# Expert phase: SiLU of the last fixed tile and of each overflow item moved earlier, item bookkeeping moved to the head of the trip, and fixed expert lists loaded in contiguous runs

A Trainium2 kernel in raw Bass, reviewed for correctness before it was run.

## The reference

~~~python
import numpy as np
import jax
import jax.numpy as jnp
def _softmax(x, axis=-1):
    return jax.nn.softmax(x, axis=axis)
def _gelu(x):
    return jax.nn.gelu(x, approximate=True)
def _silu(x):
    return jax.nn.silu(x)
def _sigmoid(x):
    return jax.nn.sigmoid(x)
def _layernorm(x, axis=-1, eps=1e-05):
    m = jnp.mean(x, axis=axis, keepdims=True)
    v = jnp.var(x, axis=axis, keepdims=True)
    return (x - m) / jnp.sqrt(v + eps)
def _scatter_add(tgt, idx, src, axis=0):
    return tgt.at[idx].add(src)
def _segment_sum(src, seg, n):
    return jax.ops.segment_sum(src, seg, n)
kernel_name = 'mk_gps_d1_gnn_r8_c28eea'
def setup_inputs(seed: int=0):
    np.random.seed(seed)
    _w = jnp.asarray
    def _rec_inputs():
        import jax
        import jax.numpy as jnp
        _gk = jax.random.key(seed)
        x = -8.776e-05 + 1 * jax.random.normal(jax.random.fold_in(_gk, 1), (1250, 1024), jnp.float32)
        src = jax.random.randint(jax.random.fold_in(_gk, 2), (40000,), 0, 1250, jnp.int32)
        dst = jax.random.randint(jax.random.fold_in(_gk, 3), (40000,), 0, 1250, jnp.int32)
        _o = jnp.argsort(dst, stable=True)
        src = src[_o]
        dst = dst[_o]
        return (x, src, dst)
    x, src, dst = _rec_inputs()
    def _L0_gnn_setup():
        import math
        import jax, jax.numpy as jnp
        import numpy as np
        N_NODES = 625
        N_EDGES = 20000
        D_IN = 1024
        D_OUT = 1024
        BN_EPS = 1e-05
        def _positional_encoding(n, d):
            pos = jnp.arange(n, dtype=jnp.float32)[:, None]
            div = jnp.exp(jnp.arange(0, d, 2, dtype=jnp.float32) * (-math.log(10000.0) / d))
            ang = pos * div
            pe = jnp.stack([jnp.sin(ang), jnp.cos(ang)], axis=-1).reshape(n, d)
            return pe
        def _gcn_conv(x, W, b, src, dst, dinv):
            xw = x @ W
            norm = (dinv[src] * dinv[dst])[:, None]
            agg = jax.ops.segment_sum(xw[src] * norm, dst, num_segments=x.shape[0])
            agg = agg + xw * (dinv * dinv)[:, None]
            return agg + b
        key = jax.random.key(seed)
        ks = jax.random.split(key, 8)
        x = jax.random.normal(ks[0], (N_NODES, D_IN), dtype=jnp.float32)
        src = jax.random.randint(ks[1], (N_EDGES,), 0, N_NODES, dtype=jnp.int32)
        dst = jax.random.randint(ks[2], (N_EDGES,), 0, N_NODES, dtype=jnp.int32)
        s1 = 1.0 / math.sqrt(D_IN)
        s2 = 1.0 / math.sqrt(D_OUT)
        W1 = jax.random.uniform(ks[3], (D_IN, D_OUT), jnp.float32, -s1, s1)
        b1 = jnp.zeros((D_OUT,), jnp.float32)
        gamma = jnp.ones((D_OUT,), jnp.float32)
        beta = jnp.zeros((D_OUT,), jnp.float32)
        W2 = jax.random.uniform(ks[4], (D_OUT, D_OUT), jnp.float32, -s2, s2)
        b2 = jnp.zeros((D_OUT,), jnp.float32)
        return {'x': x, 'src': src, 'dst': dst, 'W1': W1, 'b1': b1, 'gamma': gamma, 'beta': beta, 'W2': W2, 'b2': b2}
    _L0_gnn_all = _L0_gnn_setup()
    _L0_gnn_in = {k: v for k, v in _L0_gnn_all.items() if k in ('W1', 'b1', 'gamma', 'beta', 'W2', 'b2')}
    del _L0_gnn_all
    def _L0_mix_setup():
        import jax, jax.numpy as jnp
        import numpy as np
        B, S, D = (4, 512, 1024)
        H, DH, F = (16, 64, 256)
        EPS = 1e-08
        key = jax.random.key(seed)
        ks = jax.random.split(key, 7)
        return {'hidden_states': jax.random.normal(ks[0], (B, S, D), dtype=jnp.float32), 'Wq': jax.random.normal(ks[1], (D, D), dtype=jnp.float32) / np.sqrt(D), 'Wk': jax.random.normal(ks[2], (D, D), dtype=jnp.float32) / np.sqrt(D), 'Wv': jax.random.normal(ks[3], (D, D), dtype=jnp.float32) / np.sqrt(D), 'proj': jax.random.normal(ks[4], (DH, F), dtype=jnp.float32) / np.sqrt(DH), 'Wo': jax.random.normal(ks[5], (D, D), dtype=jnp.float32) / np.sqrt(D), 'bo': jnp.zeros((D,), dtype=jnp.float32)}
    _L0_mix_all = _L0_mix_setup()
    _L0_mix_in = {k: v for k, v in _L0_mix_all.items() if k in ('Wq', 'Wk', 'Wv', 'proj', 'Wo', 'bo')}
    del _L0_mix_all
    def _L0_ffn_setup():
        import jax, jax.numpy as jnp
        import numpy as np
        B, T, C = (4, 256, 1024)
        E, F, K = (8, 256, 2)
        key = jax.random.key(seed)
        k0, k1, k2, k3 = jax.random.split(key, 4)
        s = lambda d: 1.0 / np.sqrt(d)
        x = jax.random.normal(k0, (B, T, C), dtype=jnp.float32)
        Wr = jax.random.normal(k1, (E, C), dtype=jnp.float32) * s(C)
        W1 = jax.random.normal(k2, (E, 2 * F, C), dtype=jnp.float32) * s(C)
        W2 = jax.random.normal(k3, (E, C, F), dtype=jnp.float32) * s(F)
        return {'x': x, 'Wr': Wr, 'W1': W1, 'W2': W2}
    _L0_ffn_all = _L0_ffn_setup()
    _L0_ffn_in = {k: v for k, v in _L0_ffn_all.items() if k in ('Wr', 'W1', 'W2')}
    del _L0_ffn_all
    return {'x': x, 'src': src, 'dst': dst, 'L0_gnn_W1': _L0_gnn_in['W1'], 'L0_gnn_b1': _L0_gnn_in['b1'], 'L0_gnn_gamma': _L0_gnn_in['gamma'], 'L0_gnn_beta': _L0_gnn_in['beta'], 'L0_gnn_W2': _L0_gnn_in['W2'], 'L0_gnn_b2': _L0_gnn_in['b2'], 'L0_mix_Wq': _L0_mix_in['Wq'], 'L0_mix_Wk': _L0_mix_in['Wk'], 'L0_mix_Wv': _L0_mix_in['Wv'], 'L0_mix_proj': _L0_mix_in['proj'], 'L0_mix_Wo': _L0_mix_in['Wo'], 'L0_mix_bo': _L0_mix_in['bo'], 'L0_ffn_Wr': _L0_ffn_in['Wr'], 'L0_ffn_W1': _L0_ffn_in['W1'], 'L0_ffn_W2': _L0_ffn_in['W2']}
def reference(x, src, dst, L0_gnn_W1, L0_gnn_b1, L0_gnn_gamma, L0_gnn_beta, L0_gnn_W2, L0_gnn_b2, L0_mix_Wq, L0_mix_Wk, L0_mix_Wv, L0_mix_proj, L0_mix_Wo, L0_mix_bo, L0_ffn_Wr, L0_ffn_W1, L0_ffn_W2):
    import jax
    import jax.numpy as jnp
    def _L0_gnn_ref(x, src, dst, W1, b1, gamma, beta, W2, b2):
        import math
        import jax, jax.numpy as jnp
        import numpy as np
        N_NODES = 625
        N_EDGES = 20000
        D_IN = 1024
        D_OUT = 1024
        BN_EPS = 1e-05
        def _positional_encoding(n, d):
            pos = jnp.arange(n, dtype=jnp.float32)[:, None]
            div = jnp.exp(jnp.arange(0, d, 2, dtype=jnp.float32) * (-math.log(10000.0) / d))
            ang = pos * div
            pe = jnp.stack([jnp.sin(ang), jnp.cos(ang)], axis=-1).reshape(n, d)
            return pe
        def _gcn_conv(x, W, b, src, dst, dinv):
            xw = x @ W
            norm = (dinv[src] * dinv[dst])[:, None]
            agg = jax.ops.segment_sum(xw[src] * norm, dst, num_segments=x.shape[0])
            agg = agg + xw * (dinv * dinv)[:, None]
            return agg + b
        n = x.shape[0]
        x = x + _positional_encoding(n, x.shape[1])
        deg = jax.ops.segment_sum(jnp.ones_like(dst, dtype=x.dtype), dst, num_segments=n) + 1.0
        dinv = deg ** (-0.5)
        h = _gcn_conv(x, W1, b1, src, dst, dinv)
        mu = h.mean(axis=0)
        var = h.var(axis=0)
        h = (h - mu) * jax.lax.rsqrt(var + BN_EPS) * gamma + beta
        h = jax.nn.relu(h)
        h = _gcn_conv(h, W2, b2, src, dst, dinv)
        return jax.nn.relu(h)
    def _L0_mix_ref(hidden_states, Wq, Wk, Wv, proj, Wo, bo):
        import jax, jax.numpy as jnp
        import numpy as np
        B, S, D = (4, 512, 1024)
        H, DH, F = (16, 64, 256)
        EPS = 1e-08
        b, s, _ = hidden_states.shape
        def heads(x):
            return x.reshape(b, s, H, DH).transpose(0, 2, 1, 3)
        q = heads(hidden_states @ Wq)
        k = heads(hidden_states @ Wk)
        v = heads(hidden_states @ Wv)
        q_prime = jax.nn.relu(q @ proj)
        k_prime = jax.nn.relu(k @ proj)
        kv = jnp.einsum('bhsf,bhsd->bhfd', k_prime, v)
        attn = jnp.einsum('bhsf,bhfd->bhsd', q_prime, kv)
        norm = jnp.einsum('bhsf,bhf->bhs', q_prime, k_prime.sum(axis=2))[..., None]
        attn = attn / (norm + EPS)
        attn = attn.transpose(0, 2, 1, 3).reshape(b, s, D)
        return attn @ Wo + bo
    def _L0_ffn_ref(x, Wr, W1, W2):
        import jax, jax.numpy as jnp
        import numpy as np
        B, T, C = (4, 256, 1024)
        E, F, K = (8, 256, 2)
        Bb, Tt, Cc = x.shape
        flat = x.reshape(-1, Cc)
        N = flat.shape[0]
        logits = flat @ Wr.T
        weights, ids = jax.lax.top_k(logits, K)
        weights = jax.nn.softmax(weights, axis=-1)
        rows = jnp.arange(N)[:, None]
        router_weights = jnp.zeros((N, E), dtype=flat.dtype).at[rows, ids].add(weights)
        h = jnp.einsum('nc,efc->nef', flat, W1)
        val, gate = (h[..., :F], h[..., F:])
        act = val * jax.nn.silu(gate)
        expert_outputs = jnp.einsum('nef,ecf->nec', act, W2)
        out = jnp.einsum('nec,ne->nc', expert_outputs, router_weights)
        return out.reshape(Bb, Tt, Cc)
    xn = _layernorm(x, axis=-1)
    x = x + _L0_gnn_ref(xn, src, dst, L0_gnn_W1, L0_gnn_b1, L0_gnn_gamma, L0_gnn_beta, L0_gnn_W2, L0_gnn_b2) + _L0_mix_ref(xn[None], L0_mix_Wq, L0_mix_Wk, L0_mix_Wv, L0_mix_proj, L0_mix_Wo, L0_mix_bo)[0]
    x = x + _L0_ffn_ref(_layernorm(x, axis=-1)[None], L0_ffn_Wr, L0_ffn_W1, L0_ffn_W2)[0]
    return x
_drawn_inputs = setup_inputs
def setup_inputs(seed=0):
    import zlib
    import numpy as np
    out = dict(_drawn_inputs(seed))
    spreads = {'L0_gnn_b1': (0.0, 0.1),
     'L0_gnn_gamma': (1.0, 0.2),
     'L0_gnn_beta': (0.0, 0.1),
     'L0_gnn_b2': (0.0, 0.1),
     'L0_mix_bo': (0.0, 0.1)}
    factors = {}
    for name, (base, spread) in spreads.items():
        noise = np.random.default_rng([zlib.crc32(name.encode()), seed]).standard_normal(out[name].shape)
        drawn = base * np.exp(spread * noise) if base else spread * noise
        out[name] = jnp.asarray(drawn.astype(out[name].dtype))
    for name, factor in factors.items():
        out[name] = (out[name] * factor).astype(out[name].dtype)
    return out
~~~

## The kernel before

This version passed the check below.

Parts that the change does not touch are left out, as marked.

~~~python
from contextlib import ExitStack
import numpy as np
import concourse.bass as bass
from concourse import mybir
F32 = mybir.dt.float32
F32R = mybir.dt.float32r
BF16 = mybir.dt.bfloat16
F16 = mybir.dt.float16
I16 = mybir.dt.int16
I32 = mybir.dt.int32
U32 = mybir.dt.uint32
ALU = mybir.AluOpType
ACT = mybir.ActivationFunctionType
AX = mybir.AxisListType
N, D = 1250, 1024
T = 125
NT = N // T
ROWS = (slice(0, 112), slice(112, T))
LAND = 16 * len(ROWS)
KD = D // 128
CW = 418
NP = 3 * CW
NE = 40000
CH = 125
NCH = NE // CH
GC = 4
NG = NCH // GC
SPAN = 24
KW = NT * SPAN
NPD = 1280
KEY_STEP = 2048
ROUND_OFF = 12582912.0
HEADS, DH, FEAT = 16, 64, 256
PAIRS = HEADS // 2
EXP, FF = 8, 256
BN_EPS, LN_EPS, ATT_EPS = 1e-5, 1e-5, 1e-8
COMBOS = ((0, 0), (0, 1), (1, 0))
# ... lines 38 to 44 left out
SLABS = slab_steps()
SLAB = {k: n for n, k in enumerate(SLABS)}
ROWS_AT = SLAB[("H", 2, 0)]
CHUNKS = ((0, 4), (4, 7), (7, 9), (9, 10))
LAST = len(CHUNKS) - 1
# ... lines 50 to 62 left out
WITHIN = groups_within()
FIRST_LATE = WITHIN[("K", 1)][0]
# ... lines 65 to 71 left out
GROUP_BANK, GROUP_BEFORE = group_banks()
LN_TILES = ((0, 1), (1, 2), (2, 4), (4, 6), (6, 8), (8, 10))
PARTS = {0: (), 2: (5,), 4: (3, 4, 6, 7), 5: (2, 4, 5, 6, 7)}
V_PARTS = {1: (7,), 2: (5, 7), 3: (2, 5, 7)}
NDX = 4
# ... lines 77 to 175 left out
ORDER = steps()
INNER = {("XT", i) for i in range(1, NT)} | {("AT", p, 1) for p in range(PAIRS - 1)}
# ... lines 178 to 180 left out
OTHER = INNER | {("QP", p, 0, 0) for p in range(PAIRS - 1)}
AMID = {(6, 3): ("RT", 0), (7, 3): ("PX", 0), (8, 1): ("RT", 1), (8, 6): ("PX", 1)}
PSUM_KINDS = {"DG", "DT", "Z", "H", "HT", "XT", "V", "K", "Q", "KK", "QP", "AT",
              "O", "OT", "N", "FT", "R", "RT", "PX"}
ACT_KINDS = PSUM_KINDS - {"OT", "PX", "DG", "DT", "Q", "N"} | {"P", "ZP", "KC", "S", "RH", "LNB", "MP", "RP", "QE", "WV", "VL"}
DVE_KINDS = {"ZP", "Z", "P", "XT", "WV", "VL", "K", "QE", "KK", "S", "QP", "RC", "RH", "OT", "N", "DN", "DT",
             "FL", "FT", "RK", "RX", "SL", "MP", "RP"}
def numbered(kinds, order=ORDER):
    return {k: n + 1 for n, k in enumerate(k for k in order if k[0] in kinds)}
FULL = numbered(PSUM_KINDS)
ACTED = numbered(ACT_KINDS)
DVED = numbered(DVE_KINDS)
def places_of():
    place, before, last, turn = {}, {}, {}, 0
    for k in ORDER:
# ... lines 196 to 203 left out
        if k[0] == "OT" or k in OTHER:
            place[k] = 1 - turn
        elif k[0] in ("R", "RT"):
            place[k] = 2 + (k[0] == "RT")
        elif k[0] == "PX":
            place[k] = 3
        else:
            place[k] = turn
            turn = 1 - turn
        before[k] = last.get(place[k])
        last[place[k]] = k
    return place, before
SLOT, BEFORE = places_of()
RT_ = 128
PER = 3
CAP = PER * RT_
LT = -(-N // RT_) + PER
LIST = LT * RT_
DUMMY = EXP * LT
TILES = EXP * PER
MAX_ITEMS = EXP * (LT - PER)
GAP = 1000.0
SLABS_PER = 4
NXG = 6
NY = 4
NFL = 2
def expert_steps():
    o = [("WP", m) for m in range(SLABS_PER)] + [("W2P", 0), ("XE", 0)]
    for n in range(TILES):
        e, i = divmod(n, PER)
        if e + 1 < EXP:
            o += ([("W2P", e + 1)] if i == PER - 1 else
                  [("WP", SLABS_PER * (e + 1) + 2 * i), ("WP", SLABS_PER * (e + 1) + 2 * i + 1)])
        if n >= 2:
            o.append(("OUT", n - 2))
        if n + 1 < TILES:
            o.append(("XE", n + 1))
        if n >= 1:
            o.append(("TR", n - 1))
        o.append(("GV", n))
        if n < TILES - 1:
            o.append(("SM", n))
    return o + [("OUT", TILES - 2)]
STEPS = expert_steps()
R_ACT = numbered({"WP", "W2P", "XE", "SM", "TR", "OUT"}, STEPS)
R_DVE = numbered({"WP", "W2P", "XE", "SM", "TR"}, STEPS)
ORDERED_PE = []
for _n in range(TILES):
    ORDERED_PE += [("XE", _n + 1)] if _n + 1 < TILES else []
    ORDERED_PE += ([("TR", _n - 1)] if _n else []) + [("GV", _n)] + ([("OUT", _n - 1)] if _n else [])
R_FULL = numbered({"XE", "TR", "GV", "OUT"}, [("XE", 0)] + [k for k in ORDERED_PE if k != ("GV", TILES - 1)])
SCATTERED = [len(range(s, TILES - 1, NY)) for s in range(NY)]
def build(nc, x, src_cols, dst_cols, dst_groups, slabs, wv, w1, w2, wr, proj, feat_rows, consts, turns, tie,
          iota, keys, eye, pe, blank, before, list_blank, tokens, expert_at, item_rows, b2_rows, out):
    ctx = ExitStack()
    with ctx:
        sem = lambda name: ctx.enter_context(nc.semaphore(name))
        small = lambda name, shape, dt=F32: ctx.enter_context(nc.sbuf_tensor(name, shape, dt))
        ident = small("ident", [128, 128])
        onesf = small("onesf", [128, 128])
        ones_r = small("ones_r", [128, 128], F32R)
        eps = small("eps", [128, 1])
        rows = small("rows", [128, 5 * KD])
        b1c, gammac, betac, b2c, boc = (rows[:, KD * i:KD * i + KD] for i in range(5))
        wr_p = [small(f"wr_{n}", [128, (KD - 1) * 2 * EXP + 128], F32R) for n in ("hilo", "hi0")]
        bases = small("bases", [128, 2 * NG])
        base_i = small("base_i", [1, NG + 3], I32)
        dinv = small("dinv", [T, NT])
        nw = small("nw", [128, 6 * NT])
# ... lines 273 to 284 left out
        BIG = 2 * KD * NP * 4
# ... lines 286 to 289 left out
        R = BIG + 24576
# ... lines 291 to 326 left out
        XS = R + 50176
# ... lines 328 to 330 left out
        ZT = XS + 30720
# ... lines 332 to 400 left out
        slot = [ctx.enter_context(nc.psum_tensor(f"slot{s}", [128, 1536], F32)) for s in range(2)]
        kvb = ctx.enter_context(nc.psum_tensor("kvb", [128, 512], F32))
        lsb = ctx.enter_context(nc.psum_tensor("lsb", [128, 512], F32))
# ... lines 404 to 408 left out
        xn_d = nc.dram_tensor("xn_d", [N, D], F32, kind="Internal").ap()
        v_d = nc.dram_tensor("v_d", [N, D], F32, kind="Internal").ap()
        h_d = nc.dram_tensor("h_d", [KD, T, NT * 128], F32, kind="Internal").ap()
        adj_d = nc.dram_tensor("adj_d", [T, NPD, NT], F32, kind="Internal").ap()
        mix_d = nc.dram_tensor("mix_d", [N, D], F32, kind="Internal").ap()
        at_d = nc.dram_tensor("at_d", [KD, 2, 128, NP], F32, kind="Internal").ap()
        list_d = nc.dram_tensor("list_d", [EXP * LIST + RT_, 2], F32, kind="Internal").ap()
        flat_d = nc.dram_tensor("flat_d", [N + CAP, D], F32, kind="Internal").ap()
# ... lines 417 to 527 left out
        def cols(ps, rows_=128):
            return ps[:rows_, :].rearrange("p (q c) -> p q c", c=512)[:, :, :CW]
        def blocks(ps, n, w, rows_):
            return ps[:rows_, :n * 128].rearrange("p (j c) -> p j c", c=128)[:, :, :w]
        def qp(q, p, h):
# ... lines 533 to 541 left out
        def _(sp):
# ... lines 543 to 593 left out
            def load_ws(m):
                sp.dma_start(ws_raw[m % SLABS_PER][:, :, :].rearrange("p a c -> p (a c)"), w1[m]
                             ).then_inc(ws_landed[m % SLABS_PER], 16)
            def load_w2(e):
                sp.dma_start(w2_raw[:, :, :].rearrange("p a c -> p (a c)"), w2[e]).then_inc(w2_landed, 16)
            for k in ORDER:
                if k[0] == "LNB":
# ... lines 601 to 698 left out
                    sp.dma_start(expert_no[:, :], expert_at).then_inc(lists_in, 16)
                    sp.dma_start(item_c[:, :], item_rows).then_inc(lists_in, 16)
                elif k[0] == "FL":
                    j = k[1]
                    sp.wait_ge(dve_done, DVED[k])
                    spread(out[T * j:T * j + T, :], acc[j % 2][:, :], acc_stored[j % 2])
                    spread(flat_d[T * j:T * j + T, :],
                           flat[j % NFL][:, :], flat_stored[j % NFL])
                    if j + 2 < NT:
                        load_xm(j + 2)
            sp.wait_ge(psum_full, FULL[("N", NT - 1)])
            for m in range(SLABS_PER):
                load_ws(m)
            load_w2(0)
            sp.wait_ge(routed, 1)
            sp.wait_ge(lists_free, 1)
            list_tiles = list_d.rearrange("(t q) w -> t q w", q=RT_)
            for e in range(EXP):
                sp.dma_start(lists[:, PER * e:PER * e + PER, :],
                             list_tiles[LT * e:LT * e + PER].rearrange("i q w -> q i w")).then_inc(list_landed[min(e, 2)], 16)
            for k in STEPS:
                if k[0] == "WP" and k[1] + SLABS_PER < SLABS_PER * EXP:
                    sp.wait_ge(expert_dve, R_DVE[k])
                    load_ws(k[1] + SLABS_PER)
                elif k[0] == "W2P" and k[1] + 1 < EXP:
                    sp.wait_ge(expert_dve, R_DVE[k])
                    load_w2(k[1] + 1)
            sp.wait_ge(items_ready, 1)
            items = sp.value_load(items_n[0:1, 0:1], min_val=1, max_val=MAX_ITEMS)
            sp.wait_ge(item_made, 1)
            tile = sp.value_load(item_x[0:1, 1:2], min_val=0, max_val=DUMMY)
            sp.dma_start(lists[:, TILES, :], list_tiles[bass.ds(tile, 1), :, :].rearrange("i q w -> (i q) w")
                         ).then_inc(item_list_landed, 16)
            with sp.Fori(0, items) as r:
                sp.wait_ge(item_made, r + 1)
                sp.sem_inc(sp_passed, 1)
                owner = sp.value_load(item_x[0:1, 0:1], min_val=0, max_val=EXP - 1)
                previous = sp.value_load(item_x[0:1, 2:3], min_val=0, max_val=DUMMY)
                sp.sem_inc(item_read, 1)
                for m in range(SLABS_PER):
                    sp.wait_ge(raw_split, r * SLABS_PER + m + 1)
                    sp.sem_inc(sp_passed, 1)
                    sp.dma_start(ws_raw[m][:, :, :].rearrange("p a c -> p (a c)"),
                                 w1[bass.ds(owner * SLABS_PER + m, 1), :, :].rearrange("e p c -> (e p) c")
                                 ).then_inc(ws_landed[m], 16)
                sp.wait_ge(w2_split, r + 1)
                sp.sem_inc(sp_passed, 1)
                sp.dma_start(w2_raw[:, :, :].rearrange("p a c -> p (a c)"),
                             w2[bass.ds(owner, 1), :, :].rearrange("e p c -> (e p) c")).then_inc(w2_landed, 16)
                sp.wait_ge(added[NY - 1], r * 16 + 16 * SCATTERED[NY - 1])
                sp.sem_inc(sp_passed, 1)
                sp.dma_start(lists[:, TILES + 1, :], list_tiles[bass.ds(previous, 1), :, :].rearrange("i q w -> (i q) w")
                             ).then_inc(last_list_landed, 16)
                sp.wait_ge(item_made, r + 2)
# ... lines 753 to 755 left out
                tile = sp.value_load(item_x[0:1, 1:2], min_val=0, max_val=DUMMY)
                sp.dma_start(lists[:, TILES, :], list_tiles[bass.ds(tile, 1), :, :].rearrange("i q w -> (i q) w")
                             ).then_inc(item_list_landed, 16)
            last = sp.value_load(item_x[0:1, 2:3], min_val=0, max_val=DUMMY)
# ... lines 760 to 770 left out
        def _(pool):
# ... lines 772 to 782 left out
            for g in range(NG):
# ... lines 784 to 791 left out
                pool.dma_start(adj_d[:, bass.ds(first, SPAN), :].rearrange("p d j -> p (d j)"), stage[g % 3][:, :],
                               accum_op=ALU.add).then_inc(e_added, 16)
            pool.dma_start(list_d.rearrange("(a b) w -> a (b w)", b=RT_), list_blank).then_inc(list_cleared, 16)
            pool.dma_start(flat_d[N:N + CAP, :], blank).then_inc(blanks_in, 16)
            pool.dma_start(out[N:N + CAP, :], blank).then_inc(blanks_in, 16)
            pool.wait_ge(e_added, 16 * NG)
            pool.sem_inc(x_ended, 1)
# ... lines 799 to 826 left out
            def gather(n):
                if n % PER == 0:
                    e = n // PER
                    pool.wait_ge(list_landed[min(e, 2)], 16 if e < 2 else 16 * (EXP - 2))
                if n >= NXG:
                    pool.wait_ge(expert_full, R_FULL[("XE", n - NXG)])
                pool.sem_inc(pool_passed, 1)
                pool.indirect_dma_start(xg[n % NXG][:, :], None, flat_d, spots_of(n)).then_inc(gathered[n % NXG], 16)
            for n in range(NXG - 1):
                gather(n)
            for n in range(TILES - 1):
                if n + NXG - 1 < TILES:
                    gather(n + NXG - 1)
                if n and n % PER == 0:
                    for q in range(NY):
                        pool.wait_ge(added[q], 16 * len(range(q, n, NY)))
                pool.wait_ge(expert_act, R_ACT[("OUT", n)])
                pool.sem_inc(pool_passed, 1)
                pool.indirect_dma_start(out, spots_of(n), y[n % NY][:, :], None, compute_op=ALU.add
                                        ).then_inc(added[n % NY], 16)
                if n == TILES - 4:
                    pool.wait_ge(item_list_landed, 16)
                    pool.wait_ge(expert_full, R_FULL[("XE", TILES - NXG)])
                    pool.sem_inc(pool_passed, 1)
                    pool.indirect_dma_start(xg[0][:, :], None, flat_d, spots_of(TILES)).then_inc(item_gathered, 16)
            pool.wait_ge(items_ready, 1)
            items = pool.value_load(items_n[0:1, 0:1], min_val=1, max_val=MAX_ITEMS)
            with pool.Fori(0, items) as r:
# ... lines 855 to 864 left out
                pool.sem_inc(pool_passed, 1)
                pool.indirect_dma_start(xg[0][:, :], None, flat_d, spots_of(TILES)).then_inc(item_gathered, 16)
            pool.wait_ge(last_list_landed, items * 16 + 16)
            pool.wait_ge(added[NY - 1], items * 16 + 16 * SCATTERED[NY - 1])
# ... lines 869 to 873 left out
        def _(act):
# ... lines 875 to 882 left out
            for k in ORDER:
# ... lines 884 to 985 left out
                elif kind in ("XT", "FT"):
                    i = k[1]
                    copy(big[0][:, :, T * i:T * i + T], blocks(ps, KD, T, 128)).then_inc(act_done, 1)
                elif kind == "V":
                    i = k[1]
# ... lines 991 to 1068 left out
            def full(k):
                act.wait_ge(expert_full, R_FULL[k])
            for k in STEPS:
                kind, n = k
                if kind == "WP":
                    act.wait_ge(ws_landed[n % SLABS_PER], 16 * (n // SLABS_PER + 1))
                    if n >= 2 * SLABS_PER:
                        full(("GV", PER * (n // SLABS_PER - 1) - 1))
                    copy(ws_p[n % (2 * SLABS_PER)][0][:, :, :], ws_raw[n % SLABS_PER][:, :, :]).then_inc(expert_act, 1)
                elif kind == "W2P":
                    act.wait_ge(w2_landed, 16 * (n + 1))
                    if n >= 2:
                        full(("OUT", PER * (n - 1) - 1))
                    copy(w2_p[n % 2][0][:, :, :], w2_raw[:, :, :]).then_inc(expert_act, 1)
                elif kind == "XE":
                    full(k)
                    copy(xe_p[n % 2][0][:, :, :], blocks(wide[0], KD, RT_, 128)).then_inc(expert_act, 1)
                elif kind == "SM":
                    full(("GV", n))
                    if n:
                        act.wait_ge(expert_dve, R_DVE[("SM", n - 1)])
                    act.activation(sil[:, :], gv[n % 2][:, 0:FF], ACT.Silu).then_inc(expert_act, 1)
                elif kind == "TR":
                    full(k)
                    copy(a_p[n % 2][0][:, :, :].rearrange("p f c -> p (f c)"), turned[n % 2]).then_inc(expert_act, 1)
                elif kind == "OUT":
                    full(k)
                    if n >= NY:
                        act.wait_ge(added[n % NY], 16 * (n // NY))
                    ins = copy(y[n % NY][:, :], wide[1][:RT_, :], scale=lists[:, n, 1:2])
                    if n == TILES - 2:
                        ins.then_inc(tail_y, 1)
                        act.wait_ge(tail_y, 1)
                        act.sem_inc(expert_act, 1)
                    else:
                        ins.then_inc(expert_act, 1)
            def silu_tail(turn, tr_full):
                act.wait_ge(tail_gv, turn)
                act.wait_ge(expert_dve, R_DVE[("SM", TILES - 2)])
                act.activation(sil[:, :], gv[1][:, 0:FF], ACT.Silu).then_inc(tail_act, 1)
                act.wait_ge(tail_full, tr_full)
                copy(a_p[1][0][:, :, :].rearrange("p f c -> p (f c)"), turned[1]).then_inc(tail_act, 1)
            def out_tail(out_full, listed_, scattered):
                act.wait_ge(tail_full, out_full)
                act.wait_ge(last_list_landed, listed_)
                act.wait_ge(added[NY - 1], scattered)
                copy(y[NY - 1][:, :], wide[1][:RT_, :], scale=lists[:, TILES + 1, 1:2]).then_inc(tail_y, 1)
            act.wait_ge(items_ready, 1)
            items = act.value_load(items_n[0:1, 0:1], min_val=1, max_val=MAX_ITEMS)
            with act.Fori(0, items) as r:
                silu_tail(r + 1, r * 3 + 2)
                copy(xe_p[0][0][:, :, :], blocks(wide[0], KD, RT_, 128)).then_inc(tail_act, 1)
                for m in range(SLABS_PER):
                    if m == 2:
                        out_tail(r * 3 + 3, r * 16 + 16, r * 16 + 16 * SCATTERED[NY - 1])
                    act.wait_ge(ws_landed[m], r * 16 + 16 * (EXP + 1))
                    copy(ws_p[m][0][:, :, :], ws_raw[m][:, :, :]).then_inc(tail_act, 1)
                act.wait_ge(w2_landed, r * 16 + 16 * (EXP + 1))
                copy(w2_p[1][0][:, :, :], w2_raw[:, :, :]).then_inc(tail_act, 1)
            silu_tail(items + 1, items * 3 + 1)
            out_tail(items * 3 + 2, items * 16 + 16, items * 16 + 16 * SCATTERED[NY - 1])
        @block.vector
        def _(dve):
            links = [0]
            def link(ins):
                links[0] += 1
                ins.then_inc(chain, 1)
                dve.wait_ge(chain, links[0])
            def tt(o, a, b, op):
                return dve.tensor_tensor(o, a, b, op)
            def ts(o, a, s1, op0, s2=None, op1=None):
                return dve.tensor_scalar(o, a, s1, s2, op0, op1) if op1 is not None else \
                    dve.tensor_scalar(o, a, s1, None, op0)
            def newton(res, v, root, n, rows_, tmp):
                a, b = tmp[:rows_, 0:n], tmp[:rows_, n:2 * n]
                link(dve.reciprocal(a, root))
                link(tt(b, a, a, ALU.mult))
                link(tt(b, b, v, ALU.mult))
                link(ts(b, b, -0.5, ALU.mult, 1.5, ALU.add))
                return tt(res, a, b, ALU.mult)
            def find_bases():
                dve.wait_ge(edges_in, 16)
                link(dve.tensor_copy(grp_f[:, :], grp_i[:, :]))
                dve.tensor_reduce(gmm[:, 0:1], grp_f[:, :], AX.X, ALU.min)
                link(dve.tensor_reduce(gmm[:, 1:2], grp_f[:, :], AX.X, ALU.max))
                dve.wait_ge(ident_in, 16)
                ts(mins[:, 0:NG], ident[:NG, :NG], gmm[:, 0:1], ALU.mult)
                ts(mins[:, NG:2 * NG], ident[:NG, :NG], gmm[:, 1:2], ALU.mult).then_inc(mins_ready, 1)
            def find_keys():
# ... lines 1158 to 1171 left out
                tt(key_rel[:, :].rearrange("p (g c) -> p g c", c=GC), key[:, :].rearrange("p (g c) -> p g c", c=GC),
                   bases[:T, 0:NG].unsqueeze(2).to_broadcast([T, NG, GC]), ALU.subtract).then_inc(keys_ready, 1)
                dve.wait_ge(keys_ready, 1)
            def count_items():
# ... lines 1176 to 1224 left out
            for k in ORDER:
# ... lines 1226 to 1253 left out
                elif kind == "WR":
                    dve.wait_ge(wr_hi, 2)
                    w3 = wr_p[0][:, 0:KD * 2 * EXP].rearrange("p (k e) -> p k e", e=2 * EXP)
                    tt(w3[:, :, EXP:], wr_raw[:, :].rearrange("p (k e) -> p k e", e=EXP),
                       w3[:, :, 0:EXP].bitcast(F32), ALU.subtract).then_inc(wr_lo, 1)
                elif kind == "EO":
                    g = k[1]
# ... lines 1261 to 1329 left out
                elif kind == "P":
                    n = k[1]
                    dve.wait_ge(act_done, ACTED[k])
                    if n >= ROWS_AT + 2:
                        hi, lo = rows_p[n - ROWS_AT]
                        tt(lo, slab_raw[n % 2][:, :], hi.bitcast(F32), ALU.subtract).then_inc(dve_done, 1)
                        continue
                    tt(slab_p[n % 2][1][:, :, :].rearrange("p k c -> p (k c)"), slab_raw[n % 2][:, :],
                       slab_p[n % 2][0][:, :, :].bitcast(F32).rearrange("p k c -> p (k c)"), ALU.subtract
                       ).then_inc(dve_done, 1)
                elif kind == "H":
# ... lines 1341 to 1354 left out
                    link(tt(nw[:, 4:5], bmv[:, 0:1], bsc[:, 0:1], ALU.mult))
                    tt(bsc[:, 1:2], betac[:, f:f + 1], nw[:, 4:5], ALU.subtract).then_inc(bn_affine, 1)
                elif kind in ("XT", "FT"):
                    i = k[1]
                    dve.wait_ge(act_done, ACTED[k])
                    tt(big[1][:, :, T * i:T * i + T], blocks(ps, KD, T, 128),
                       big[0][:, :, T * i:T * i + T].bitcast(F32), ALU.subtract).then_inc(dve_done, 1)
                elif kind == "WV":
                    hi, lo = wv_p[k[1]]
                    dve.wait_ge(act_done, ACTED[k])
                    tt(lo, wv_raw[k[1]][:, :], hi.bitcast(F32), ALU.subtract).then_inc(dve_done, 1)
                elif kind == "VL":
                    dve.wait_ge(act_done, ACTED[k])
                    tt(v_cols(v_p[1][:, :, :]), v_cols(v_raw[:, :, :]),
                       v_cols(v_p[0][:, :, :].bitcast(F32)), ALU.subtract).then_inc(dve_done, 1)
                elif kind in ("K", "QE"):
                    parts = k_s if kind == "K" else q_s
# ... lines 1372 to 1413 left out
                elif kind == "RH":
# ... lines 1415 to 1418 left out
                    hi, lo = (att_p[q][:, :] if p < PAIRS - 1 else big[q][:, p, :] for q in range(2))
                    tt(lo, num[:, :], hi.bitcast(F32), ALU.subtract).then_inc(dve_done, 1)
                elif kind == "OT":
                    f = k[1]
                    dve.wait_ge(psum_full, u)
                    if f == 1:
                        dve.tensor_copy(mix_half[0][:, :, :], blocks(ps, NT, 128, T)[:, :NT // 2])
                        dve.tensor_copy(mix_half[1][:, :, :], blocks(ps, NT, 128, T)[:, NT // 2:]).then_inc(dve_done, 1)
                        continue
                    if 1 < f < KD - 1:
                        dve.wait_ge(mix_stored[0], LAND * (f - 1))
                    dve.tensor_copy(mixn[f // (KD - 1)][:, :, :], blocks(ps, NT, 128, T)).then_inc(dve_done, 1)
                elif k == ("N", NT - 1):
                    i = k[1]
# ... lines 1433 to 1484 left out
                elif kind in ("RK", "RW", "RX", "SL"):
# ... lines 1486 to 1507 left out
                    elif kind == "RW":
# ... lines 1509 to 1514 left out
                        link(dve.tensor_reduce(m2, rt, AX.X, ALU.add))
                        tt(df, m2, m1, ALU.subtract).then_inc(exp_in, 1)
                        ts(hot[:, a:b, 0, :], rk, 0.0, ALU.is_equal)
                        if c < LAST:
# ... lines 1519 to 1573 left out
            for k in STEPS:
                kind, n = k
                if kind == "WP":
                    hi, lo = ws_p[n % (2 * SLABS_PER)]
                    acted(k)
                    ins = tt(lo[:, :, :], ws_raw[n % SLABS_PER][:, :, :], hi[:, :, :].bitcast(F32), ALU.subtract)
                    if n >= SLABS_PER * (EXP - 1):
                        ins.then_inc(raw_split, 1)
                        dve.wait_ge(raw_split, n - SLABS_PER * (EXP - 1) + 1)
                        dve.sem_inc(expert_dve, 1)
                    else:
                        ins.then_inc(expert_dve, 1)
                elif kind == "W2P":
                    hi, lo = w2_p[n % 2]
                    acted(k)
                    ins = tt(lo[:, :, :], w2_raw[:, :, :], hi[:, :, :].bitcast(F32), ALU.subtract)
                    if n == EXP - 1:
                        ins.then_inc(w2_split, 1)
                        dve.wait_ge(w2_split, 1)
                        dve.sem_inc(expert_dve, 1)
                    else:
                        ins.then_inc(expert_dve, 1)
                elif kind == "XE":
                    hi, lo = xe_p[n % 2]
                    acted(k)
                    ins = tt(lo[:, :, :], blocks(wide[0], KD, RT_, 128), hi[:, :, :].bitcast(F32), ALU.subtract)
                    if n == TILES - 1:
                        ins.then_inc(tail_xe, 1)
                        dve.wait_ge(tail_xe, 1)
                        dve.sem_inc(expert_dve, 1)
                    else:
                        ins.then_inc(expert_dve, 1)
                elif kind == "SM":
                    acted(k)
                    if n >= 2:
                        dve.wait_ge(expert_full, R_FULL[("TR", n - 2)])
                    tt(act_t[n % 2][:, :], gv[n % 2][:, FF:2 * FF], sil[:, :], ALU.mult).then_inc(expert_dve, 1)
                elif kind == "TR":
                    hi, lo = a_p[n % 2]
                    acted(k)
                    tt(lo[:, :, :].rearrange("p f c -> p (f c)"), turned[n % 2],
                       hi[:, :, :].bitcast(F32).rearrange("p f c -> p (f c)"), ALU.subtract).then_inc(expert_dve, 1)
            def act_tail(turn):
                dve.wait_ge(tail_act, turn * 8 + 1)
                tt(act_t[1][:, :], gv[1][:, FF:2 * FF], sil[:, :], ALU.mult).then_inc(tail_low, 1)
                dve.wait_ge(tail_act, turn * 8 + 2)
                tt(a_p[1][1][:, :, :].rearrange("p f c -> p (f c)"), turned[1],
                   a_p[1][0][:, :, :].bitcast(F32).rearrange("p f c -> p (f c)"), ALU.subtract).then_inc(tail_low, 1)
            items = dve.value_load(items_n[0:1, 0:1], min_val=1, max_val=MAX_ITEMS)
            with dve.Fori(0, items) as r:
                act_tail(r)
                dve.wait_ge(tail_act, r * 8 + 3)
                tt(xe_p[0][1][:, :, :], blocks(wide[0], KD, RT_, 128), xe_p[0][0][:, :, :].bitcast(F32), ALU.subtract
                   ).then_inc(tail_xe, 1)
                for m in range(SLABS_PER):
                    dve.wait_ge(tail_act, r * 8 + m + 4)
                    tt(ws_p[m][1][:, :, :], ws_raw[m][:, :, :], ws_p[m][0][:, :, :].bitcast(F32), ALU.subtract
                       ).then_inc(raw_split, 1)
                dve.wait_ge(tail_act, r * 8 + 8)
                tt(w2_p[1][1][:, :, :], w2_raw[:, :, :], w2_p[1][0][:, :, :].bitcast(F32), ALU.subtract
                   ).then_inc(w2_split, 1)
                dve.wait_ge(item_read, r + 1)
                item_link(ts(item_x[:, 2:3], first, GAP, ALU.add), r)
                next_item(r)
                dve.sem_inc(item_made, 1)
            act_tail(items)
        @block.tensor
        def _(ten):
            def free_slot(k):
                before = BEFORE[k]
                if before:
                    if before[0] == "H" and before[1] == 1:
                        ten.wait_ge(h_biased, before[2] + 1)
                    elif before[0] == "DG":
                        ten.wait_ge(deg_ready, 1)
                    elif before[0] == "Q":
                        ten.wait_ge(dve_done, DVED[("QE", before[1], 1)])
                    elif before[0] == "AT" and before[2] == 0:
                        ten.wait_ge(act_done, ACTED[before])
                        ten.wait_ge(nrm_low, before[1] + 1)
                    elif before[0] == "PX":
                        ten.wait_ge(dve_done, DVED[("SL", before[1])])
                    elif before[0] in LAST_READER_DVE:
                        if before[0] == "Z":
# ... lines 1658 to 1995 left out
            def dved(k):
                ten.wait_ge(expert_dve, R_DVE[k])
            def rows_turned(src):
                for j in range(KD):
                    mm = ten.transpose(wide[0][:, 128 * j:128 * j + RT_], src[:, 128 * j:128 * j + 128], ident[:, :])
                return mm
            def act_turned(s_):
                for f in range(2):
                    mm = ten.transpose(turned[s_][:, RT_ * f:RT_ * f + RT_], act_t[s_][:, 128 * f:128 * f + 128], ident[:, :])
                return mm
            def out_product(s_, w_):
                for f in range(2):
                    for c, (a, b) in enumerate(COMBOS):
                        for q in range(2):
                            mm = ten.matmul(wide[1][:RT_, 512 * q:512 * q + 512], a_p[s_][a][:, f, :],
                                            w_[b][:, f, 512 * q:512 * q + 512],
                                            start=(f == 0 and c == 0), stop=(f == 1 and c == 2))
                return mm
            def gate_value_part(s_, xe, w_, kt):
                for c, (a, b) in enumerate(COMBOS):
                    mm = ten.matmul(gv[s_][:RT_, :], xe[a][:, kt, :], w_[b][:, kt % 2, :],
                                    start=(kt == 0 and c == 0), stop=(kt == KD - 1 and c == 2))
                return mm
            def expert_rows(n):
                ten.wait_ge(gathered[n % NXG], 16 * (n // NXG + 1))
                if n:
                    dved(("XE", n - 1))
                rows_turned(xg[n % NXG]).then_inc(expert_full, 1)
            expert_rows(0)
            for n in range(TILES):
                e = n // PER
                dved(("XE", n))
                for kt in range(KD):
                    m = SLABS_PER * e + kt // 2
                    if n % PER == 0 and kt % 2 == 0:
                        dved(("WP", m))
                    mm = gate_value_part(n % 2, xe_p[n % 2], ws_p[m % (2 * SLABS_PER)], kt)
                    if kt == 1 and n + 1 < TILES:
                        expert_rows(n + 1)
                    if kt == 3 and n:
                        dved(("SM", n - 1))
                        act_turned((n - 1) % 2).then_inc(expert_full, 1)
                mm.then_inc(expert_full if n < TILES - 1 else tail_gv, 1)
                if n:
                    dved(("TR", n - 1))
                    dved(("W2P", (n - 1) // PER))
                    if n >= 2:
                        ten.wait_ge(expert_act, R_ACT[("OUT", n - 2)])
                    out_product((n - 1) % 2, w2_p[(n - 1) // PER % 2]).then_inc(expert_full, 1)
            def finish(turn):
                ten.wait_ge(tail_low, turn * 2 + 1)
                act_turned(1).then_inc(tail_full, 1)
                ten.wait_ge(tail_low, turn * 2 + 2)
                ten.wait_ge(w2_split, turn + 1)
                ten.wait_ge(tail_y, turn + 1)
                out_product(1, w2_p[1]).then_inc(tail_full, 1)
            ten.wait_ge(items_ready, 1)
            items = ten.value_load(items_n[0:1, 0:1], min_val=1, max_val=MAX_ITEMS)
            with ten.Fori(0, items) as r:
                ten.wait_ge(item_gathered, r * 16 + 16)
                ten.wait_ge(tail_xe, r + 1)
                rows_turned(xg[0]).then_inc(tail_full, 1)
                finish(r)
                ten.wait_ge(tail_xe, r + 2)
                for kt in range(KD):
                    if kt % 2 == 0:
                        ten.wait_ge(raw_split, SLABS_PER * r + SLABS_PER + kt // 2 + 1)
                    mm = gate_value_part(1, xe_p[0], ws_p[kt // 2], kt)
                mm.then_inc(tail_gv, 1)
            finish(items)
LAST_READER_DVE = {"DT", "Z", "XT", "FT", "K", "Q", "KK", "QP", "OT", "N", "PX"}
# ... lines 2067 to 2071 left out
def kernel(x, src, dst, L0_gnn_W1, L0_gnn_b1, L0_gnn_gamma, L0_gnn_beta, L0_gnn_W2, L0_gnn_b2,
# ... lines 2073 to 2088 left out
    arrays = {
# ... lines 2090 to 2100 left out
        "turns": np.tile(np.arange(NG, dtype=np.float32)[None], (128, 1)),
        "keys": np.tile((np.arange(NT)[None] * KEY_STEP + np.arange(SPAN)[:, None]).reshape(1, -1), (T, 1)
# ... lines 2103 to 2105 left out
        "tie": np.tile(np.tril(np.ones((EXP, EXP), np.float32), -1).reshape(1, -1), (T, 1)),
        "iota": np.tile(np.arange(N, dtype=np.float16)[None], (T, 1)),
        "pe": encoding().reshape(NT, T, KD, 128).transpose(2, 1, 0, 3).reshape(KD, T, NT * 128),
        "w1": w1,
        "b2_rows": np.tile(f(L0_gnn_b2).reshape(1, D), (T, 1)),
# ... lines 2111 to 2114 left out
        "tokens": np.stack([np.tile(np.arange(N, dtype=np.int32).reshape(NT, T).T[:, :, None], (1, 1, 2)
                                    ).view(np.float32), np.zeros((T, NT, 2), np.float32)], axis=3
                           ).reshape(T, NT * 4),
        "item_rows": np.concatenate([np.tile(np.arange(PER, LT) * RT_, EXP),
                                     (np.arange(EXP)[:, None] * LT + np.arange(PER, LT)).reshape(-1) - GAP,
                                     np.arange(1, 9) * LT - GAP]).astype(np.float32)[None],
        "expert_at": np.tile(np.arange(EXP, dtype=np.float32)[None] * LIST, (T, 1)),
# ... lines 2122 to 2124 left out
    args = {k: nc.dram_tensor(k + "_dram", v.shape, mybir.dt.from_np(v.dtype), kind="ExternalInput").ap()
            for k, v in arrays.items()}
    out = nc.dram_tensor("out_dram", (N + CAP, D), F32, kind="ExternalOutput").ap()
# ... lines 2128 to 2131 left out
~~~

## The change

The change shortens the overflow loop of the expert phase. The SiLU and product of the last fixed tile join the ordinary step list, and each overflow item does its own at the end of its trip, so a trip starts directly with the transposed activations. Vector picks the next item at the start of the trip, so that SP can fetch its list sooner. The lists of the fixed tiles are loaded with three consecutive entries per partition, which gives each partition one contiguous run instead of three short ones.

~~~diff
--- before.py
+++ after.py
@@ -239,20 +239,18 @@
         if n + 1 < TILES:
             o.append(("XE", n + 1))
         if n >= 1:
             o.append(("TR", n - 1))
-        o.append(("GV", n))
-        if n < TILES - 1:
-            o.append(("SM", n))
+        o += [("GV", n), ("SM", n)]
     return o + [("OUT", TILES - 2)]
 STEPS = expert_steps()
 R_ACT = numbered({"WP", "W2P", "XE", "SM", "TR", "OUT"}, STEPS)
 R_DVE = numbered({"WP", "W2P", "XE", "SM", "TR"}, STEPS)
 ORDERED_PE = []
 for _n in range(TILES):
     ORDERED_PE += [("XE", _n + 1)] if _n + 1 < TILES else []
     ORDERED_PE += ([("TR", _n - 1)] if _n else []) + [("GV", _n)] + ([("OUT", _n - 1)] if _n else [])
-R_FULL = numbered({"XE", "TR", "GV", "OUT"}, [("XE", 0)] + [k for k in ORDERED_PE if k != ("GV", TILES - 1)])
+R_FULL = numbered({"XE", "TR", "GV", "OUT"}, [("XE", 0)] + ORDERED_PE)
 SCATTERED = [len(range(s, TILES - 1, NY)) for s in range(NY)]
 def build(nc, x, src_cols, dst_cols, dst_groups, slabs, wv, w1, w2, wr, proj, feat_rows, consts, turns, tie,
           iota, keys, eye, pe, blank, before, list_blank, tokens, expert_at, item_rows, b2_rows, out):
     ctx = ExitStack()
@@ -713,10 +711,10 @@
             sp.wait_ge(routed, 1)
             sp.wait_ge(lists_free, 1)
             list_tiles = list_d.rearrange("(t q) w -> t q w", q=RT_)
             for e in range(EXP):
-                sp.dma_start(lists[:, PER * e:PER * e + PER, :],
-                             list_tiles[LT * e:LT * e + PER].rearrange("i q w -> q i w")).then_inc(list_landed[min(e, 2)], 16)
+                sp.dma_start(lists[:, PER * e:PER * e + PER, :].rearrange("q i w -> q (i w)"),
+                             list_d[LIST * e:LIST * e + CAP, :].rearrange("(q i) w -> q (i w)", i=PER)).then_inc(list_landed[min(e, 2)], 16)
             for k in STEPS:
                 if k[0] == "WP" and k[1] + SLABS_PER < SLABS_PER * EXP:
                     sp.wait_ge(expert_dve, R_DVE[k])
                     load_ws(k[1] + SLABS_PER)
@@ -1101,12 +1099,9 @@
                         act.wait_ge(tail_y, 1)
                         act.sem_inc(expert_act, 1)
                     else:
                         ins.then_inc(expert_act, 1)
-            def silu_tail(turn, tr_full):
-                act.wait_ge(tail_gv, turn)
-                act.wait_ge(expert_dve, R_DVE[("SM", TILES - 2)])
-                act.activation(sil[:, :], gv[1][:, 0:FF], ACT.Silu).then_inc(tail_act, 1)
+            def high_tail(tr_full):
                 act.wait_ge(tail_full, tr_full)
                 copy(a_p[1][0][:, :, :].rearrange("p f c -> p (f c)"), turned[1]).then_inc(tail_act, 1)
             def out_tail(out_full, listed_, scattered):
                 act.wait_ge(tail_full, out_full)
@@ -1115,18 +1110,20 @@
                 copy(y[NY - 1][:, :], wide[1][:RT_, :], scale=lists[:, TILES + 1, 1:2]).then_inc(tail_y, 1)
             act.wait_ge(items_ready, 1)
             items = act.value_load(items_n[0:1, 0:1], min_val=1, max_val=MAX_ITEMS)
             with act.Fori(0, items) as r:
-                silu_tail(r + 1, r * 3 + 2)
+                high_tail(r * 3 + 2)
                 copy(xe_p[0][0][:, :, :], blocks(wide[0], KD, RT_, 128)).then_inc(tail_act, 1)
                 for m in range(SLABS_PER):
-                    if m == 2:
+                    if m == 3:
                         out_tail(r * 3 + 3, r * 16 + 16, r * 16 + 16 * SCATTERED[NY - 1])
                     act.wait_ge(ws_landed[m], r * 16 + 16 * (EXP + 1))
                     copy(ws_p[m][0][:, :, :], ws_raw[m][:, :, :]).then_inc(tail_act, 1)
                 act.wait_ge(w2_landed, r * 16 + 16 * (EXP + 1))
                 copy(w2_p[1][0][:, :, :], w2_raw[:, :, :]).then_inc(tail_act, 1)
-            silu_tail(items + 1, items * 3 + 1)
+                act.wait_ge(tail_gv, r + 1)
+                act.activation(sil[:, :], gv[1][:, 0:FF], ACT.Silu).then_inc(tail_act, 1)
+            high_tail(items * 3 + 1)
             out_tail(items * 3 + 2, items * 16 + 16, items * 16 + 16 * SCATTERED[NY - 1])
         @block.vector
         def _(dve):
             links = [0]
@@ -1606,38 +1603,39 @@
                 elif kind == "SM":
                     acted(k)
                     if n >= 2:
                         dve.wait_ge(expert_full, R_FULL[("TR", n - 2)])
-                    tt(act_t[n % 2][:, :], gv[n % 2][:, FF:2 * FF], sil[:, :], ALU.mult).then_inc(expert_dve, 1)
+                    tt(act_t[n % 2][:, :], gv[n % 2][:, FF:2 * FF], sil[:, :], ALU.mult
+                       ).then_inc(expert_dve if n < TILES - 1 else tail_low, 1)
                 elif kind == "TR":
                     hi, lo = a_p[n % 2]
                     acted(k)
                     tt(lo[:, :, :].rearrange("p f c -> p (f c)"), turned[n % 2],
                        hi[:, :, :].bitcast(F32).rearrange("p f c -> p (f c)"), ALU.subtract).then_inc(expert_dve, 1)
-            def act_tail(turn):
+            def low_tail(turn):
                 dve.wait_ge(tail_act, turn * 8 + 1)
-                tt(act_t[1][:, :], gv[1][:, FF:2 * FF], sil[:, :], ALU.mult).then_inc(tail_low, 1)
-                dve.wait_ge(tail_act, turn * 8 + 2)
                 tt(a_p[1][1][:, :, :].rearrange("p f c -> p (f c)"), turned[1],
                    a_p[1][0][:, :, :].bitcast(F32).rearrange("p f c -> p (f c)"), ALU.subtract).then_inc(tail_low, 1)
             items = dve.value_load(items_n[0:1, 0:1], min_val=1, max_val=MAX_ITEMS)
             with dve.Fori(0, items) as r:
-                act_tail(r)
-                dve.wait_ge(tail_act, r * 8 + 3)
-                tt(xe_p[0][1][:, :, :], blocks(wide[0], KD, RT_, 128), xe_p[0][0][:, :, :].bitcast(F32), ALU.subtract
-                   ).then_inc(tail_xe, 1)
-                for m in range(SLABS_PER):
-                    dve.wait_ge(tail_act, r * 8 + m + 4)
-                    tt(ws_p[m][1][:, :, :], ws_raw[m][:, :, :], ws_p[m][0][:, :, :].bitcast(F32), ALU.subtract
-                       ).then_inc(raw_split, 1)
-                dve.wait_ge(tail_act, r * 8 + 8)
-                tt(w2_p[1][1][:, :, :], w2_raw[:, :, :], w2_p[1][0][:, :, :].bitcast(F32), ALU.subtract
-                   ).then_inc(w2_split, 1)
                 dve.wait_ge(item_read, r + 1)
                 item_link(ts(item_x[:, 2:3], first, GAP, ALU.add), r)
                 next_item(r)
                 dve.sem_inc(item_made, 1)
-            act_tail(items)
+                low_tail(r)
+                dve.wait_ge(tail_act, r * 8 + 2)
+                tt(xe_p[0][1][:, :, :], blocks(wide[0], KD, RT_, 128), xe_p[0][0][:, :, :].bitcast(F32), ALU.subtract
+                   ).then_inc(tail_xe, 1)
+                for m in range(SLABS_PER):
+                    dve.wait_ge(tail_act, r * 8 + m + 3)
+                    tt(ws_p[m][1][:, :, :], ws_raw[m][:, :, :], ws_p[m][0][:, :, :].bitcast(F32), ALU.subtract
+                       ).then_inc(raw_split, 1)
+                dve.wait_ge(tail_act, r * 8 + 7)
+                tt(w2_p[1][1][:, :, :], w2_raw[:, :, :], w2_p[1][0][:, :, :].bitcast(F32), ALU.subtract
+                   ).then_inc(w2_split, 1)
+                dve.wait_ge(tail_act, r * 8 + 8)
+                tt(act_t[1][:, :], gv[1][:, FF:2 * FF], sil[:, :], ALU.mult).then_inc(tail_low, 1)
+            low_tail(items)
         @block.tensor
         def _(ten):
             def free_slot(k):
                 before = BEFORE[k]
@@ -2034,9 +2032,9 @@
                         expert_rows(n + 1)
                     if kt == 3 and n:
                         dved(("SM", n - 1))
                         act_turned((n - 1) % 2).then_inc(expert_full, 1)
-                mm.then_inc(expert_full if n < TILES - 1 else tail_gv, 1)
+                mm.then_inc(expert_full, 1)
                 if n:
                     dved(("TR", n - 1))
                     dved(("W2P", (n - 1) // PER))
                     if n >= 2:
~~~

## The check

The check is the build for the chip, then a run in the instruction-level simulator with its race detector on. The run must end, and the outputs must be finite and agree with the reference within bounds. The ways it can end:

A. it passes
B. a data race: two accesses to the same memory (SBUF, PSUM or DRAM) that nothing orders, a PSUM bank conflict among them
C. a semaphore race: a wait that different increments can meet, or an increment or clear that is not ordered with a wait and can change what the wait sees
D. deadlock or hang: instructions wait on each other for ever, whether the build finds the cycle, the simulator stops, or the run times out
E. NaN or inf turns up in an output or on the way
F. wrong values: finite, but they differ from the reference by more than the check allows
G. a read of memory that was never written or still holds another tile's data, or an access out of bounds
H. the build refuses the kernel: no space, an operand or instruction that the hardware rules do not allow, or a check of the builder such as low-precision accumulation
I. the chip stops the program with an error

## The review, before the run

**Step numbering.** `R_FULL` now counts `("GV", 23)`, and PE increments `expert_full` in that order: TR 22, GV 23, OUT 22. ACT runs OUT 21, TR 22, SM 23, OUT 22, and each `expert_full` wait is on PE work that needs no later ACT step. DVE's SM 23 is the last entry of `R_DVE` and goes to `tail_low` instead. No wait uses that entry, because the SM waits of PE and ACT go only up to SM 22, and every other entry comes before it. Safe.

**`tail_act`.** ACT makes eight increments per trip: high copy 1, xe 2, slabs 3–6, w2 7, SiLU 8. DVE waits for `turn * 8 + 1`, `r * 8 + 2`, `r * 8 + m + 3`, `r * 8 + 7` and `r * 8 + 8`. They match, and the final `low_tail(items)` gets `items * 8 + 1`.

**`tail_low`.** SM 23 gives 1 and each trip adds 2. `finish(r)` waits for 2r+1 and 2r+2. They match.

**`tail_full`, `tail_gv`, `tail_xe`, `tail_y`.** Three `tail_full` increments per trip agree with `r * 3 + 2` and `r * 3 + 3`. `tail_gv` is raised once in trip r and awaited as r+1. The other two are unchanged.

**Reuse of `gv[1]`, `sil`, `act_t[1]`, `a_p[1]`.** PE overwrites `gv[1]` only after `finish(r)`, which has waited for DVE's product. ACT overwrites `sil` after `tail_full` r*3+2, which lies behind the same product. `act_t[1]` is rewritten after `tail_act` shows that its transpose is done. Safe.

**`out_tail` at `m == 3`.** The slab loads it now follows need `item_made` and `raw_split` values raised before this trip, and SP issues them before the last list. No cycle.

**`item_x`.** DVE writes it after `item_read` r+1. SP raises that after reading owner and previous, and after the preceding trip's `tile` read. Moving the update forward is safe.

**Shapes of the list DMA.** Both sides are `[128, 6]`: `CAP` = 384 = 128·3 rows of two words, contiguous in `list_d`. In bounds.

**Meaning of the list DMA (least trust).** Before, `lists[q, 3e+i]` held rank 128i+q of expert e. Now `"(q i) w -> q (i w)"` gives rank 3q+i. For tiles 0–22 this is a harmless permutation, since gather, weight and scatter all use the same column `n`.

Tile 23 differs. It is gathered with column 23, so its rows are ranks 3q+2 of expert 7. Its output is produced in trip 0 of the overflow loop by `out_tail`, which scales by `lists[:, TILES + 1, 1:2]`. That column comes from `list_tiles[bass.ds(previous, 1), :, :]`, which is still 128 consecutive entries.

For the old version to be right, the initial `previous` must be tile 7·13+2 = 93, that is ranks 256+q. Its initialisation is not shown and is untouched by the change. Partition 0 now holds the token of rank 2 but takes the weight of rank 256, and the scatter, in unshown Pool lines, presumably takes its row from the same column.

An even split gives expert 7 about 312 tokens. About 104 of them (ranks 2, 5, 8, …) then lose its contribution. Ranks 256–311 receive another token's output, on top of their own wherever tile 21 or 22 already served them. If expert 7 has under 257 tokens, the whole tile goes to the blanks with zero weight.

An expert output has rms near 0.6 and a weight near 0.5, so errors of a few tenths land on over a hundred rows. Everything stays finite. Overflow items themselves remain consistent, because both of their lists come from `list_tiles`.

**Side risk.** Tile 23's scatter now names tokens that tiles 21 and 22 also accumulate. The Trainium skill's DMA page says that accumulating DMAs on the same bytes need a wait between them. If the unshown Pool lines wait only on `added[NY - 1]`, a row-exact detector could report that first.

Chances: A 5%, B 7%, C 3%, D 3%, E 1%, F 78%, G 1%, H 1%, I 1%.

Forecast: F

## The result

The version gave wrong values.

~~~text
output 0 (1250, 1024): relative error 1.285e-01 (under 2e-2 is asked for); farthest at (1073, 430): -3.145282745361328 for -0.5935755968093872
~~~

## The repair

A later version passed the same check. Against the failing version:

~~~diff
--- before.py
+++ after.py
@@ -705,21 +705,26 @@
                     if j + 2 < NT:
                         load_xm(j + 2)
             sp.wait_ge(psum_full, FULL[("N", NT - 1)])
             for m in range(SLABS_PER):
                 load_ws(m)
             load_w2(0)
             sp.wait_ge(routed, 1)
             sp.wait_ge(lists_free, 1)
             list_tiles = list_d.rearrange("(t q) w -> t q w", q=RT_)
-            for e in range(EXP):
+            for e in range(EXP - 1):
                 sp.dma_start(lists[:, PER * e:PER * e + PER, :].rearrange("q i w -> q (i w)"),
-                             list_d[LIST * e:LIST * e + CAP, :].rearrange("(q i) w -> q (i w)", i=PER)).then_inc(list_landed[min(e, 2)], 16)
+                             list_d[LIST * e:LIST * e + CAP, :].rearrange("(q i) w -> q (i w)", i=PER)
+                             ).then_inc(list_landed[min(e, 2)], 16)
+            sp.dma_start(lists[:, TILES - PER:TILES, :], list_tiles[LT * (EXP - 1):LT * (EXP - 1) + PER].rearrange("i q w -> q i w")
+                         ).then_inc(list_landed[2], 16)
+            for n in range(3):
+                sp.wait_ge(gathered[n], 16)
             for k in STEPS:
                 if k[0] == "WP" and k[1] + SLABS_PER < SLABS_PER * EXP:
                     sp.wait_ge(expert_dve, R_DVE[k])
                     load_ws(k[1] + SLABS_PER)
                 elif k[0] == "W2P" and k[1] + 1 < EXP:
                     sp.wait_ge(expert_dve, R_DVE[k])
                     load_w2(k[1] + 1)
             sp.wait_ge(items_ready, 1)
             items = sp.value_load(items_n[0:1, 0:1], min_val=1, max_val=MAX_ITEMS)
~~~

## Why

**The fault.** The change loads each expert's three fixed columns with `list_d[LIST * e:LIST * e + CAP, :].rearrange("(q i) w -> q (i w)", i=PER)`. `CAP` is 3·128 = 384 entries. The old form, `list_tiles[...].rearrange("i q w -> q i w")`, put entry 128i+q of expert e in `lists[q, 3e+i]`. The new form puts entry 3q+i there.

For tiles 0 to 22 this only permutes tokens among an expert's tiles. The ordinary Pool code gathers and scatters tile n with `spots_of(n)`, and ACT weights it with `scale=lists[:, n, 1:2]`. All three move together.

Tile 23 is split between two lists. Its gather, `gather(23)`, reads column 23, which now holds entries 3q+2 of expert 7. `STEPS` ends at `("OUT", TILES - 2)`, so its output is left to the overflow loop. In trip 0, PE's `finish(0)` forms the product, and ACT's `out_tail` scales it by `lists[:, TILES + 1, 1:2]`.

SP fills that column from `list_tiles[bass.ds(previous, 1), :, :]`. This is one tile of 128 consecutive entries, which the change did not touch. LT = 10 + 3 = 13, so expert 7's third tile is 7·13 + 2 = 93, holding entries 256+q.

Partition q therefore holds the expert output of entry 3q+2 with the weight of entry 256+q. The two agree only where 3q+2 = 256+q, at q = 127. The scatter's source of rows is not printed; Pool's `pool.wait_ge(last_list_landed, items * 16 + 16)` before its last part suggests the same column 25.

If so, tokens of entries 2, 5, 8 and so on lose expert 7's share, and tokens from entry 256 on gain another token's output. All values stay finite, which fits the reported relative error 1.285e-01. With 1250·2/8 ≈ 312 tokens per expert, listed in row order, row 1073 would have a rank near 268, inside 256–311. That fits the farthest element, but neither the count nor the order is shown.

**The repair.** The loop becomes `for e in range(EXP - 1)`, and expert 7 is loaded from `list_tiles[LT * (EXP - 1):LT * (EXP - 1) + PER].rearrange("i q w -> q i w")` into `lists[:, TILES - PER:TILES, :]`. Column 23 is again `list_tiles[93]`, the tile the later reload must name. This cures the mismatch. Experts 0 to 6 keep the contiguous form, because every tile of theirs uses one column throughout. `list_landed[2]` still receives 5 + 1 = 6 = `EXP - 2` completions.

The added `for n in range(3): sp.wait_ge(gathered[n], 16)` delays whatever SP issues next, the weight loads first, behind the first three gathers. The weight loads go to `ws_raw` and `w2_raw`, which are not operands of the gathers. By the printed code it has nothing to do with the values; no run separates it from the list lines.

The new `SM` step, `high_tail`, `low_tail`, `m == 3` and the earlier `next_item` all remain in the passing version, so they are not the cause.

**Not settled.** The initial value of `previous` is not printed. It must name tile 93 for the earlier version to have been right. How many rows were wrong is not reported either.

## On a chip

Yes: the two lists disagree through address arithmetic alone, so a chip would add outputs scaled by another token's weight, to wrong rows if the scatter reads column 25 as it seems to, and nothing in the code would raise an error for it. This rests on the code and the simulator's wrong values; no chip run is shown.

## The review in hindsight

The review forecast F and named the cause. The deciding step was to follow the permuted lists past the load: "For tiles 0–22 this is a harmless permutation, since gather, weight and scatter all use the same column `n`", and then "Tile 23 differs." It found the second reader, `lists[:, TILES + 1, 1:2]`, saw that it is filled from an untouched layout, and worked out tile 93 against entries 3q+2.

It marked as unseen the initial `previous` and the scatter's rows, which was fair. Its side risk, a race between tile 23's scatter and those of tiles 21 and 22, was not what the tool reported. Its checks of the counters and of the moved SiLU stand: the repair left those lines alone and the later version passed. Its "errors of a few tenths" can stand only as a typical size, since the farthest element was off by about 2.55. No other flaw shows.

## What to carry to other kernels

When a load permutes the entries of an index list, find every place where the same items are fetched again by another path, and compare the two layouts with numbers. Here 3q+i met 128i+q. Check gather, weight and scatter each for the copy of the list that it reads: a step that still reads the old layout no longer matches the permuted ones. Look first at the last tile before a hand-over from unrolled steps to a runtime loop, since its first half and second half may read different copies.
